# A change to a kernel

A Trainium2 kernel in Tile. Each change is traced through the code before it is run; then its result is given, and at the end why.

## The inputs

From the reference program:

~~~python
kernel_name = 'mk_conv_preact_d2_conv_nhwc32_4b165c'
def setup_inputs(seed: int = 0):
    np.random.seed(seed)
    _w = jnp.asarray
    def _rec_inputs():
        import jax
        import jax.numpy as jnp
        _gk = jax.random.key(seed)
        x = -0.0002928 + 1 * jax.random.normal(jax.random.fold_in(_gk, 1), (16, 256, 32, 32), jnp.float32)
        return x
    x = _rec_inputs()
    def _L0_conv_setup():
        import jax, jax.numpy as jnp
        import numpy as np
        B, C, W, H = (16, 256, 32, 32)
        HEADS = 4
        key = jax.random.key(seed)
        ks = jax.random.split(key, 9)
        d = C // HEADS
        return {'x': jax.random.normal(ks[0], (B, C, W, H), jnp.float32), 'Wq': jax.random.normal(ks[1], (C, C), jnp.float32) * 0.05, 'bq': jax.random.normal(ks[2], (C,), jnp.float32) * 0.05, 'Wk': jax.random.normal(ks[3], (C, C), jnp.float32) * 0.05, 'bk': jax.random.normal(ks[4], (C,), jnp.float32) * 0.05, 'Wv': jax.random.normal(ks[5], (C, C), jnp.float32) * 0.05, 'bv': jax.random.normal(ks[6], (C,), jnp.float32) * 0.05, 'rel_h': jax.random.normal(ks[7], (1, HEADS, d, 1, H), jnp.float32), 'rel_w': jax.random.normal(ks[8], (1, HEADS, d, W, 1), jnp.float32)}
    _L0_conv_all = _L0_conv_setup()
    _L0_conv_in = {k: v for k, v in _L0_conv_all.items() if k in ('Wq', 'bq', 'Wk', 'bk', 'Wv', 'bv', 'rel_h', 'rel_w', )}
    del _L0_conv_all
    def _L1_conv_setup():
        import jax, jax.numpy as jnp
        import numpy as np
        B, C, W, H = (16, 256, 32, 32)
        HEADS = 4
        key = jax.random.key(seed)
        ks = jax.random.split(key, 9)
        d = C // HEADS
        return {'x': jax.random.normal(ks[0], (B, C, W, H), jnp.float32), 'Wq': jax.random.normal(ks[1], (C, C), jnp.float32) * 0.05, 'bq': jax.random.normal(ks[2], (C,), jnp.float32) * 0.05, 'Wk': jax.random.normal(ks[3], (C, C), jnp.float32) * 0.05, 'bk': jax.random.normal(ks[4], (C,), jnp.float32) * 0.05, 'Wv': jax.random.normal(ks[5], (C, C), jnp.float32) * 0.05, 'bv': jax.random.normal(ks[6], (C,), jnp.float32) * 0.05, 'rel_h': jax.random.normal(ks[7], (1, HEADS, d, 1, H), jnp.float32), 'rel_w': jax.random.normal(ks[8], (1, HEADS, d, W, 1), jnp.float32)}
    _L1_conv_all = _L1_conv_setup()
    _L1_conv_in = {k: v for k, v in _L1_conv_all.items() if k in ('Wq', 'bq', 'Wk', 'bk', 'Wv', 'bv', 'rel_h', 'rel_w', )}
    del _L1_conv_all
    return {
        "x": x,
        "L0_conv_Wq": _L0_conv_in["Wq"],
        "L0_conv_bq": _L0_conv_in["bq"],
        "L0_conv_Wk": _L0_conv_in["Wk"],
        "L0_conv_bk": _L0_conv_in["bk"],
        "L0_conv_Wv": _L0_conv_in["Wv"],
        "L0_conv_bv": _L0_conv_in["bv"],
        "L0_conv_rel_h": _L0_conv_in["rel_h"],
        "L0_conv_rel_w": _L0_conv_in["rel_w"],
        "L1_conv_Wq": _L1_conv_in["Wq"],
        "L1_conv_bq": _L1_conv_in["bq"],
        "L1_conv_Wk": _L1_conv_in["Wk"],
        "L1_conv_bk": _L1_conv_in["bk"],
        "L1_conv_Wv": _L1_conv_in["Wv"],
        "L1_conv_bv": _L1_conv_in["bv"],
        "L1_conv_rel_h": _L1_conv_in["rel_h"],
        "L1_conv_rel_w": _L1_conv_in["rel_w"],
    }
~~~

## The kernel

This version passes the check below.

~~~python
from contextlib import ExitStack
from itertools import chain
import concourse.bass as bass
import concourse.tile as tile
from concourse import mybir
from concourse.masks import make_identity
from concourse._compat import with_exitstack
F32 = mybir.dt.float32
F32R = mybir.dt.float32r
I32 = mybir.dt.int32
AF = mybir.ActivationFunctionType
ALU = mybir.AluOpType
AX = mybir.AxisListType
SYNC = mybir.DependencyInfo(mybir.DependencyClass.Sync, mybir.DependencyReason.DATA)
P = 128
HALF = 512
G = 16
EPS = 1e-5
SHIFT = 36.0
DEN_LO = 1e-22
DEN_HI = 1e24
class Shape:
    def __init__(self, x, layers):
        self.B, self.C, self.W, self.H = x.shape
        self.N = self.W * self.H
        self.NL = len(layers)
        self.HEADS = layers[0]["rel_h"].shape[1]
        self.D = self.C // self.HEADS
        self.CC = self.C // P
        self.NT = self.N // P
        self.NH = self.N // HALF
        self.GT = self.H // G
        self.COUNT = self.C * self.W * self.GT
        assert (self.D, self.CC, self.NT, self.NH, self.NL) == (64, 2, 8, 2, 2)
def flat(ap):
    return ap.rearrange("p w h -> p (w h)")
def rows(t, h):
    return t.rearrange("p c (w h) -> p (c w) h", h=h)
@with_exitstack
def fast_path(ctx, tc, sh, x, layers, out, W, den_all, token):
    nc = tc.nc
    B, C, H, N, CC, NT, NH, D, GT = (
        sh.B, sh.C, sh.H, sh.N, sh.CC, sh.NT, sh.NH, sh.D, sh.GT
    )
    NL = sh.NL
    Q = NT // 2
    XH = HALF // H
    xpool = ctx.enter_context(tc.tile_pool(name="xpool", bufs=5))
    gnpool = ctx.enter_context(tc.tile_pool(name="gnpool", bufs=2))
    small = ctx.enter_context(tc.tile_pool(name="small", bufs=2))
    kqpool = ctx.enter_context(tc.tile_pool(name="kqpool", bufs=2))
    vpool = ctx.enter_context(tc.tile_pool(name="vpool", bufs=2))
    ppool = ctx.enter_context(tc.tile_pool(name="ppool", bufs=12))
    apool = ctx.enter_context(tc.tile_pool(name="apool", bufs=3))
    fpool = ctx.enter_context(tc.tile_pool(name="fpool", bufs=2))
    opool = ctx.enter_context(tc.tile_pool(name="opool", bufs=2))
    dpool = ctx.enter_context(tc.tile_pool(name="dpool", bufs=2, space=bass.MemoryType.DRAM))
    ps_s = ctx.enter_context(tc.tile_pool(name="ps_s", bufs=1, space=bass.MemoryType.PSUM))
    xt = {}
    def load_x(b):
        xt[b] = xpool.tile([P, CC, N], F32, tag="x", name=f"x_{b}")
        for cc in range(CC):
            nc.sync.dma_start(xt[b][:, cc, :], flat(x[b, cc * P : (cc + 1) * P]))
    def load_raw(name, parts):
        raw = ppool.tile([P, 2, HALF], F32, tag="p", name=name)
        for a, (l, part) in enumerate(parts):
            nc.sync.dma_start(
                raw[:, a, :].rearrange("p (oc c) -> p oc c", c=C),
                layers[l][part].rearrange("(oc p) c -> p oc c", p=P),
            )
        return raw, parts
    def transposed(tag, raw, parts):
        ps = psum2(tag, raw.name + "_t")
        for a in range(2):
            for cc in range(CC):
                for oc in range(CC):
                    nc.tensor.transpose(
                        ps[:, a, cc * C + oc * P : cc * C + (oc + 1) * P],
                        raw[:, a, oc * C + cc * P : oc * C + (cc + 1) * P],
                        W.ident,
                    )
        for a, (l, part) in enumerate(parts):
            w = {"Wq": W.wq, "Wk": W.wk, "Wv": W.wv}[part][l]
            nc.scalar.copy(w.rearrange("p a c -> p (a c)"), ps[:, a, :])
    units = [(b, 0) for b in range(3)]
    for b in range(3, B):
        units += [(b - 3, 1), (b, 0)]
    units += [(b, 1) for b in range(B - 3, B)]
    NU = len(units)
    ks, qs, abt, vts, xns = {}, {}, {}, {}, {}
    def psum2(tag, name):
        return ps_s.tile([P, 2, HALF], F32, tag=tag, name=name)
    QUARTERS = slice(0, D), slice(D, P)
    LO, HI = QUARTERS
    BANKS = ((LO, 0), (HI, 1)), ((LO, 1), (HI, 0))
    def stretches(products):
        done = []
        def word():
            if len(done) == 1:
                done.append(nc.gpsimd.memset(token, 0.0).ins)
                tc.add_manual_dep(done[1], done[0].name, SYNC, reason="first stretch done")
        def of(t):
            if t == 1:
                word()
            for ins in products(t):
                if t == 0:
                    done[:] = [ins.ins]
                elif len(done) == 2:
                    tc.add_manual_dep(ins.ins, done.pop().name, SYNC, reason="second stretch")
        of.word = word
        return of
    reds, negs, sums, rss = {}, {}, {}, {}
    def grouped(t, g):
        return t.rearrange("p c (w g t) -> p g (c w) t", g=G, t=GT)[:, g]
    def of_group(u, g, func, into, **bias):
        junk = small.tile([P, CC * sh.W, GT], F32, tag="junk", name=f"junk_{u}_{g}")
        nc.scalar.activation(
            junk, grouped(xt[units[u][0]], g), func, accum_out=into[:, g : g + 1], **bias
        )
    def norm_sums(u, gs):
        if u not in reds:
            reds[u] = small.tile([P, G], F32, tag="red", name=f"red_{u}")
        for g in gs:
            of_group(u, g, AF.Identity, reds[u])
    def zeroed(tag, name):
        pm = psum2(tag, name)[:, 0, :G]
        nc.vector.memset(pm, 0.0)
        return pm
    def mean_of_rows(pm, red):
        def products(t):
            for c in QUARTERS:
                yield nc.tensor.matmul(
                    pm[c, :], W.avg[QUARTERS[t], :D], red[QUARTERS[t], :],
                    start=False, stop=True, skip_group_check=True,
                )
        return stretches(products)
    def norm_mean(u, pm):
        def out_of_psum():
            negs[u] = small.tile([P, G], F32, tag="neg", name=f"neg_{u}")
            nc.scalar.mul(negs[u], pm, -1.0)
            sums[u] = small.tile([P, G], F32, tag="sum", name=f"sum_{u}")
        return mean_of_rows(pm, reds.pop(u)), out_of_psum
    def norm_squares(u, gs):
        for g in gs:
            of_group(u, g, AF.Square, sums[u], bias=negs[u][:, g : g + 1])
    def norm_var(u, pm):
        def out_of_psum():
            var = small.tile([P, G], F32, tag="var", name=f"var_{u}")
            nc.scalar.activation(var, pm, AF.Identity, bias=W.eps)
            rstd = small.tile([P, G], F32, tag="rstd", name=f"rstd_{u}")
            nc.gpsimd.tensor_tensor(rstd, var, W.mhalf[:, :G], ALU.pow)
            shift = small.tile([P, G], F32, tag="nshift", name=f"nshift_{u}")
            nc.gpsimd.tensor_tensor(shift, negs.pop(u), rstd, ALU.mult)
            rss[u] = (rstd, shift)
            xns[u] = gnpool.tile([P, CC, N], F32, tag="gn", name=f"xn_{u}")
        return mean_of_rows(pm, sums.pop(u)), out_of_psum
    def norm_apply(u, gs):
        rstd, shift = rss[u]
        for g in gs:
            nc.scalar.activation(
                grouped(xns[u], g),
                grouped(xt[units[u][0]], g),
                AF.Identity,
                bias=shift[:, g : g + 1],
                scale=rstd[:, g : g + 1],
            )
    def project(u, pr, which, pk):
        l = units[u][1]
        w, bias = (W.wk, W.bk) if which == "k" else (W.wq, W.bq)
        def products(t):
            for cc in range(CC):
                for rs, nh in BANKS[t]:
                    for h, c in enumerate(QUARTERS):
                        c0 = pr * P + h * D
                        yield nc.tensor.matmul(
                            pk[c, nh, :],
                            w[l][rs, cc, c0 : c0 + D],
                            xns[u][rs, cc, nh * HALF : (nh + 1) * HALF],
                            start=(t == 0 and cc == 0),
                            stop=(t == 1 and cc == CC - 1),
                            skip_group_check=True,
                        )
        def out_of_psum():
            t = kqpool.tile([P, N], F32, tag=which, name=f"{which}_{u}_{pr}")
            nc.scalar.activation(
                t.rearrange("p (a n) -> p a n", a=NH), pk, AF.Identity, bias=bias[l][:, pr : pr + 1]
            )
            (ks if which == "k" else qs)[u, pr] = t
        return stretches(products), out_of_psum
    def values(u, g, pv):
        l = units[u][1]
        if g == 0:
            vts[u] = vpool.tile([P, NT, C], F32, tag="v", name=f"v_{u}")
        pv = pv.rearrange("p a (b c) -> p a b c", c=C)
        def products(t):
            for i in range(2):
                for cc in range(CC):
                    for rs, a in BANKS[t]:
                        for x, c in enumerate(QUARTERS):
                            j0 = (4 * g + 2 * a + i) * P + x * D
                            yield nc.tensor.matmul(
                                pv[c, a, i, :],
                                xns[u][rs, cc, j0 : j0 + D],
                                W.wv[l][rs, cc, :],
                                start=(t == 0 and cc == 0 and i == 0),
                                stop=(t == 1 and cc == CC - 1 and i == 1),
                                skip_group_check=True,
                            )
        def out_of_psum():
            nc.scalar.copy(
                vts[u][:, 4 * g : 4 * g + 4, :].rearrange("p (a b) c -> p a b c", a=2), pv
            )
        return stretches(products), out_of_psum
    def positions(u, pr, pa):
        l = units[u][1]
        pa = pa.rearrange("p h (e r) -> p h e r", r=D)
        def products(t):
            if t == 1:
                return
            for j in range(NT):
                for rs, h in BANKS[0]:
                    for x, c in enumerate(QUARTERS):
                        j0 = j * P + x * D
                        yield nc.tensor.matmul(
                            pa[c, h, j, :],
                            qs[u, pr][rs, j0 : j0 + D],
                            W.rel[l][rs, pr, :],
                            start=(j == 0),
                            stop=(j == NT - 1),
                            skip_group_check=True,
                        )
        def out_of_psum():
            abt[u, pr] = kqpool.tile([P, 2, NT, D], F32, tag="abt", name=f"abt_{u}_{pr}")
            nc.scalar.copy(abt[u, pr], pa)
        return stretches(products), out_of_psum
    seeds, probs, accs, outs = {}, {}, {}, {}
    def seed(blk, j, tag):
        u, pr, half = blk
        ps = psum2(tag, f"ps_{u}_{pr}_{half}_{j}")
        ab = abt[u, pr][:, :, j, :]
        nc.vector.tensor_tensor(
            ps.rearrange("p h (w y) -> p h w y", y=H),
            ab[:, :, :H].unsqueeze(2).to_broadcast([P, 2, XH, H]),
            ab[:, :, H + half * XH : H + (half + 1) * XH]
            .unsqueeze(3)
            .to_broadcast([P, 2, XH, H]),
            ALU.add,
        )
        seeds[blk, j] = ps
    def scores(blk, j):
        u, pr, half = blk
        ps = seeds.pop((blk, j))
        for h, hs in enumerate(QUARTERS):
            for x, c in enumerate(QUARTERS):
                j0 = j * P + x * D
                nc.tensor.matmul(
                    ps[c, h, :],
                    ks[u, pr][hs, j0 : j0 + D],
                    qs[u, pr][hs, half * HALF : (half + 1) * HALF],
                    start=False,
                    stop=True,
                    skip_group_check=True,
                )
        p = ppool.tile([P, 2, HALF], F32, tag="p", name=f"p_{u}_{pr}_{half}_{j}")
        nc.scalar.activation(p, ps, AF.Exp, bias=W.shift)
        probs[blk, j] = p
    def add_up(blk, j):
        u, pr, half = blk
        if j == 0:
            return
        if j == 1:
            accs[blk] = apool.tile([P, 2, HALF], F32, tag="acc", name=f"acc_{u}_{pr}_{half}")
            nc.vector.tensor_tensor(accs[blk], probs[blk, 0], probs[blk, 1], ALU.add)
        else:
            nc.vector.tensor_tensor(accs[blk], accs[blk], probs[blk, j], ALU.add)
    QUART = HALF // 2
    def attend(blk, po):
        u, pr, half = blk
        def products(t):
            for j in range(NT):
                p = probs[blk, j]
                for rs, a in BANKS[t]:
                    for h, c in enumerate(QUARTERS):
                        c0 = pr * P + h * D
                        yield nc.tensor.matmul(
                            po[c, a, :QUART],
                            vts[u][rs, j, c0 : c0 + D],
                            p[rs, h, a * QUART : (a + 1) * QUART],
                            start=(t == 0 and j == 0),
                            stop=(t == 1 and j == NT - 1),
                            skip_group_check=True,
                        )
        return stretches(products)
    index, rdens = {}, {}
    def sums_of_p(two, po):
        R = P // 4
        for a in range(2):
            for x, blk in enumerate(two):
                for h in range(2):
                    r0 = (2 * x + h) * R
                    nc.tensor.matmul(
                        po[r0 : r0 + R, a, QUART:],
                        W.ones[:, :R],
                        accs[blk][:, h, a * QUART : (a + 1) * QUART],
                        start=True, stop=True, tile_position=(0, r0), skip_group_check=True,
                    )
    def take_out(blk, po):
        u, pr, half = blk
        if half == 0:
            outs[u, pr] = opool.tile([P, 3, HALF], F32, tag="od", name=f"od_{u}_{pr}")
            nc.scalar.copy(
                outs[u, pr][:, 0, :].rearrange("p (a n) -> p a n", a=2), po[:, :, :QUART]
            )
            return
        od = outs[u, pr]
        nc.scalar.copy(
            od[:, 1:3, :].rearrange("p z (a n) -> p z a n", a=2),
            po.rearrange("p a (z n) -> p z a n", z=2),
        )
        R = P // 4
        n = index[blk]
        for x in range(2):
            for h in range(2):
                r0 = (2 * x + h) * R
                nc.sync.dma_start(
                    den_all[h * D : (h + 1) * D, n - 1 + x, :], od[r0 : r0 + 1, 2, :]
                )
    def reciprocals(u, pr):
        n = index[u, pr, 0]
        r8 = fpool.tile([P, 2, 8], F32, tag="r8", name=f"r8_{u}_{pr}")
        nc.vector.reciprocal(r8, den_all[:, n : n + 2, :])
        rd = dpool.tile([2, 2, HALF], F32, tag="rd", name=f"rd_{u}_{pr}")
        for x in range(2):
            nc.sync.dma_start(rd[:, x, :].rearrange("h (a b) -> h a b", b=8), r8[:, x, :])
        rdens[u, pr] = opool.tile([P, 2, HALF], F32, tag="rden", name=f"rden_{u}_{pr}")
        for h in range(2):
            nc.sync.dma_start(
                rdens[u, pr][h * D : (h + 1) * D],
                rd[h : h + 1].to_broadcast([D, 2, HALF]),
            )
    def finish(u, pr):
        b, l = units[u]
        xs = xt[b][:, pr, :]
        o = outs.pop((u, pr))[:, 0:2, :].rearrange("p a n -> p (a n)")
        rden = rdens.pop((u, pr)).rearrange("p a n -> p (a n)")
        nc.vector.tensor_tensor(o, o, rden, ALU.mult)
        nc.vector.scalar_tensor_tensor(xs, o, W.bv[l][:, pr : pr + 1], xs, ALU.add, ALU.add)
        if l == NL - 1:
            nc.sync.dma_start(flat(out[b, pr * P : (pr + 1) * P]), xs)
    blocks = [(u, pr, half) for u in range(NU) for pr in range(CC) for half in range(NH)]
    for n, blk in enumerate(blocks):
        index[blk] = n
    BPU = CC * NH
    ring = ["b", "c", "a", "d"]
    def nothing(*_):
        return None
    def prepare(u, b):
        x, y = ring[3], ring[2]
        if b == 0:
            return (
                values(u, 1, psum2(x, f"pv_{u}_1")),
                project(u, 1, "q", psum2(y, f"pq_{u}_1")),
            )
        if b == 1:
            return (
                project(u, 1, "k", psum2(x, f"pk_{u}_1")),
                positions(u, 1, psum2(y, f"pa_{u}_1")),
            )
        u += 1
        if u == NU:
            return (nothing, nothing), (nothing, nothing)
        if b == 2:
            return (
                project(u, 0, "q", psum2(x, f"pq_{u}_0")),
                project(u, 0, "k", psum2(y, f"pk_{u}_0")),
            )
        return (
            values(u, 0, psum2(x, f"pv_{u}_0")),
            positions(u, 0, psum2(y, f"pa_{u}_0")),
        )
    def block(n):
        blk = blocks[n]
        u, b = divmod(n, BPU)
        half = blk[2]
        before = blocks[n - 2][:2] if half == 0 and n > 0 else None
        after = blocks[n + 1] if n + 1 < len(blocks) else None
        one, two = u + 1 < NU, u + 2 < NU
        pieces = u + 1 < NU or b < 2
        f0, f1, f2, f3 = ring
        if half == 1:
            add_up(blocks[n - 1], 7)
        for j in range(1, 4):
            scores(blk, j)
        if b == 2 and u + 3 < NU and units[u + 3][0] not in xt:
            load_x(units[u + 3][0])
        (first, first_out), (second, second_out) = prepare(u, b)
        first(0)
        if b == 0 and one:
            norm_apply(u + 1, range(0, 1))
        if b == 1 and two:
            norm_sums(u + 2, range(9, 11))
        seed(blk, 4, f1)
        scores(blk, 4)
        add_up(blk, 1)
        if half == 0:
            if before:
                reciprocals(*before)
            add_up(blk, 2)
        if b == 0 and one:
            norm_apply(u + 1, range(1, 5))
        if b == 1 and two:
            norm_sums(u + 2, range(11, 12))
        if b == 2 and two:
            norm_squares(u + 2, range(0, 5))
        second(0)
        if half == 1:
            second_out()
        first(1)
        first_out()
        seed(blk, 5, f0)
        scores(blk, 5)
        if half == 0:
            add_up(blk, 3)
            second(1)
            second_out()
        seed(blk, 6, f1)
        scores(blk, 6)
        if pieces and half == 0:
            ring[2:] = f3, f2
        seed(blk, 7, ring[2])
        scores(blk, 7)
        if half == 1:
            add_up(blk, 2)
            add_up(blk, 3)
        add_up(blk, 4)
        if after:
            seed(after, 0, f0)
        if before:
            finish(*before)
        if b == 0 and one:
            norm_apply(u + 1, range(5, 9))
        if b == 0 and two:
            norm_sums(u + 2, range(0, 2))
        if b == 1 and two:
            norm_sums(u + 2, range(12, G))
        if b == 1 and one:
            norm_apply(u + 1, range(9, 11))
        if b == 2 and two:
            norm_squares(u + 2, range(5, 11))
        po = psum2(ring[3], f"po_{n}")
        values_of_p = attend(blk, po)
        values_of_p(0)
        if two and half == 1:
            mean, mean_out = (norm_mean if b == 1 else norm_var)(u + 2, zeroed(f1, f"pm_{n}"))
            mean(0)
        if after:
            scores(after, 0)
        if two and half == 1:
            mean(1)
            values_of_p.word()
            mean_out()
        add_up(blk, 5)
        if half == 1:
            add_up(blk, 6)
            add_up(blk, 7)
        if after:
            for j in range(1, 4):
                seed(after, j, ring[j % 3])
        if half == 0:
            add_up(blk, 6)
        if b == 0 and two:
            norm_sums(u + 2, range(2, 9))
        if b == 1 and one:
            norm_apply(u + 1, range(11, G))
        if b == 2 and two:
            norm_squares(u + 2, range(11, G))
        values_of_p(1)
        if half == 1:
            sums_of_p(blocks[n - 1 : n + 1], po)
        take_out(blk, po)
    load_x(0)
    raw0 = load_raw("raw0", [(0, "Wq"), (0, "Wk")])
    W.load_rest(nc.scalar, 0)
    raw1 = load_raw("raw1", [(0, "Wv"), (1, "Wv")])
    load_x(1)
    raw2 = load_raw("raw2", [(1, "Wq"), (1, "Wk")])
    load_x(2)
    W.load_rest(nc.sync, 1)
    def by_group(t, g0=0, g1=G):
        return t.rearrange("p c (w g t) -> p (c w) g t", g=G, t=GT)[:, :, g0:g1, :]
    def spread(t, g0=0, g1=G):
        return (
            t[:, g0:g1].unsqueeze(1).unsqueeze(3).to_broadcast([P, CC * sh.W, g1 - g0, GT])
        )
    def reduced(u):
        red = small.tile([P, CC, G], F32, tag="first_red", name=f"first_red_{u}")
        for cc in range(CC):
            nc.vector.tensor_reduce(
                red[:, cc, :],
                xt[units[u][0]][:, cc, :].rearrange("p (w g t) -> p g w t", g=G, t=GT),
                AX.XY,
                ALU.add,
            )
        return red
    def first_mean(u, pm, red):
        for cc in range(CC):
            nc.tensor.matmul(pm, W.avg, red[:, cc, :], start=(cc == 0), stop=(cc == CC - 1))
        negs[u] = small.tile([P, G], F32, tag="neg", name=f"neg_{u}")
        nc.scalar.mul(negs[u], pm, -1.0)
        sums[u] = small.tile([P, G], F32, tag="sum", name=f"sum_{u}")
        xns[u] = gnpool.tile([P, CC, N], F32, tag="gn", name=f"xn_{u}")
    def centred(u, g0, g1):
        nc.vector.tensor_tensor(
            by_group(xns[u], g0, g1),
            by_group(xt[units[u][0]], g0, g1),
            spread(negs[u], g0, g1),
            ALU.add,
        )
    def first_var(u, pm, red):
        nc.tensor.matmul(pm, W.avg, red, start=True, stop=True)
        var = small.tile([P, G], F32, tag="var", name=f"var_{u}")
        nc.vector.tensor_scalar(var, pm, EPS, None, ALU.add)
        rstd = small.tile([P, G], F32, tag="rstd", name=f"rstd_{u}")
        nc.gpsimd.tensor_tensor(rstd, var, W.mhalf[:, :G], ALU.pow)
        shift = small.tile([P, G], F32, tag="nshift", name=f"nshift_{u}")
        nc.gpsimd.tensor_tensor(shift, negs[u], rstd, ALU.mult)
        rss[u] = (rstd, shift)
    G1, G2 = G // 2 + 1, G // 4 + 1
    transposed("a", *raw0)
    transposed("b", *raw1)
    pm0 = psum2("c", "pm_0")
    first_mean(0, pm0[:, 0, :G], reduced(0))
    norm_squares(0, range(G1))
    centred(0, G1, G)
    sq = ppool.tile([P, 2, HALF], F32, tag="p", name="first_sq_0")
    sq = sq.rearrange("p a n -> p (a n)")[:, : CC * sh.W * (G - G1) * GT].rearrange(
        "p (w g t) -> p w g t", g=G - G1, t=GT
    )
    nc.vector.tensor_tensor(sq, by_group(xns[0], G1), by_group(xns[0], G1), ALU.mult)
    nc.vector.tensor_reduce(
        sums[0][:, G1:], sq.rearrange("p w g t -> p g w t"), AX.XY, ALU.add
    )
    first_var(0, pm0[:, 1, :G], sums.pop(0))
    transposed("a", *raw2)
    pm1 = psum2("d", "pm_1")
    first_mean(1, pm1[:, 0, :G], reduced(1))
    centred(0, G2, G1)
    norm_apply(0, range(G2))
    nc.vector.tensor_tensor(
        by_group(xns[0], G2), by_group(xns[0], G2), spread(rss[0][0], G2), ALU.mult
    )
    (q, q_out), (k, k_out) = (
        project(0, 0, which, psum2(tag, f"p{which}_0_0")) for which, tag in (("q", "b"), ("k", "c"))
    )
    q(0)
    k(0)
    q(1)
    q_out()
    k(1)
    k_out()
    centred(1, 0, G)
    red = small.tile([P, CC, G], F32, tag="first_red", name="first_sums_1")
    for cc in range(CC):
        sq = ppool.tile([P, 2, HALF], F32, tag="p", name=f"first_sq_1{cc}")
        sq = sq.rearrange("p a n -> p (a n)")
        nc.vector.tensor_tensor(sq, xns[1][:, cc, :], xns[1][:, cc, :], ALU.mult)
        nc.vector.tensor_reduce(
            red[:, cc, :], sq.rearrange("p (w g t) -> p g w t", g=G, t=GT), AX.XY, ALU.add
        )
    nc.vector.tensor_tensor(sums[1], red[:, 0, :], red[:, 1, :], ALU.add)
    ab, ab_out = positions(0, 0, psum2("a", "pa_0_0"))
    ab(0)
    ab_out()
    first_var(1, pm1[:, 1, :G], sums.pop(1))
    for j in range(3):
        seed(blocks[0], j, ring[j])
    v, v_out = values(0, 0, psum2("d", "pv_0_0"))
    v(0)
    scores(blocks[0], 0)
    v(1)
    v_out()
    seed(blocks[0], 3, ring[0])
    for n in range(len(blocks)):
        block(n)
    reciprocals(*blocks[-1][:2])
    finish(*blocks[-1][:2])
@with_exitstack
def general_path(ctx, tc, sh, x, layers, out, W):
    nc = tc.nc
    C, H, N, CC, NT, NH, D, GT, HEADS = (
        sh.C, sh.H, sh.N, sh.CC, sh.NT, sh.NH, sh.D, sh.GT, sh.HEADS
    )
    one = ctx.enter_context(tc.tile_pool(name="g_one", bufs=1))
    gn = ctx.enter_context(tc.tile_pool(name="g_gn", bufs=2))
    work = ctx.enter_context(tc.tile_pool(name="g_work", bufs=2))
    pp = ctx.enter_context(tc.tile_pool(name="g_p", bufs=5))
    ps2 = ctx.enter_context(tc.tile_pool(name="g_ps", bufs=2, space=bass.MemoryType.PSUM))
    ps1 = ctx.enter_context(tc.tile_pool(name="g_pt", bufs=2, space=bass.MemoryType.PSUM))
    pso = ctx.enter_context(tc.tile_pool(name="g_po", bufs=2, space=bass.MemoryType.PSUM))
    rel = []
    for l, lw in enumerate(layers):
        rel_l = one.tile([P, CC, N], F32, tag=f"rel{l}", name=f"g_rel{l}")
        for hd in range(HEADS):
            r0, pr = (hd % 2) * D, hd // 2
            rh = work.tile([P, H], F32, tag="rh", name=f"g_rh{l}{hd}")
            rw = work.tile([P, sh.W], F32, tag="rw", name=f"g_rw{l}{hd}")
            nc.sync.dma_start(rh[r0 : r0 + D], lw["rel_h"][0, hd].rearrange("d x y -> d (x y)"))
            nc.sync.dma_start(rw[r0 : r0 + D], lw["rel_w"][0, hd].rearrange("d x y -> d (x y)"))
            nc.vector.tensor_tensor(
                rel_l[r0 : r0 + D, pr, :].rearrange("p (w y) -> p w y", y=H),
                rh[r0 : r0 + D].unsqueeze(1).to_broadcast([D, sh.W, H]),
                rw[r0 : r0 + D].unsqueeze(2).to_broadcast([D, sh.W, H]),
                ALU.add,
            )
        rel.append(rel_l)
    def group_mean(src, name):
        red = work.tile([P, CC, G], F32, tag="red", name=f"g_red{name}")
        for cc in range(CC):
            nc.vector.tensor_reduce(
                red[:, cc, :],
                src[:, cc, :].rearrange("p (w g t) -> p g w t", g=G, t=GT),
                AX.XY,
                ALU.add,
            )
        pm = ps1.tile([P, HALF], F32, tag="t", name=f"g_pm{name}")
        for cc in range(CC):
            nc.tensor.matmul(
                pm[:, :G], W.avg, red[:, cc, :], start=(cc == 0), stop=(cc == CC - 1)
            )
        return pm[:, :G].unsqueeze(2).to_broadcast([P, G, GT])
    def per_column(t):
        return t.unsqueeze(1).to_broadcast([P, CC * sh.W, H])
    def layer(xb, l):
        pm = group_mean(xb, f"m{l}")
        mean = work.tile([P, H], F32, tag="mean", name=f"g_mean{l}")
        nc.vector.tensor_copy(mean.rearrange("p (g t) -> p g t", t=GT), pm)
        xc = gn.tile([P, CC, N], F32, tag="gn", name=f"g_xc{l}")
        nc.gpsimd.tensor_tensor(rows(xc, H), rows(xb, H), per_column(mean), ALU.subtract)
        sq = gn.tile([P, CC, N], F32, tag="gn", name=f"g_sq{l}")
        nc.gpsimd.tensor_tensor(sq, xc, xc, ALU.mult)
        pv = group_mean(sq, f"v{l}")
        var = work.tile([P, H], F32, tag="var", name=f"g_var{l}")
        nc.vector.tensor_scalar(
            var.rearrange("p (g t) -> p g t", t=GT), pv, EPS, None, ALU.add
        )
        rstd = work.tile([P, H], F32, tag="rstd", name=f"g_rstd{l}")
        nc.gpsimd.tensor_tensor(rstd, var, W.mhalf, ALU.pow)
        nc.gpsimd.tensor_tensor(rows(xc, H), rows(xc, H), per_column(rstd), ALU.mult)
        vt = one.tile([P, NT, C], F32, tag="v", name=f"g_v{l}")
        for t in range(NT):
            pt = ps1.tile([P, HALF], F32, tag="t", name=f"g_pv{l}{t}")
            for cc in range(CC):
                nc.tensor.matmul(
                    pt[:, :C],
                    xc[:, cc, t * P : (t + 1) * P],
                    W.wv[l][:, cc, :],
                    start=(cc == 0),
                    stop=(cc == CC - 1),
                )
            nc.scalar.copy(vt[:, t, :], pt[:, :C])
        kq = {}
        for pr in range(CC):
            for which, w, bias in (("k", W.wk, W.bk), ("q", W.wq, W.bq)):
                pk = ps2.tile([P, NH, HALF], F32, tag="s", name=f"g_p{which}{l}{pr}")
                for nh in range(NH):
                    for cc in range(CC):
                        nc.tensor.matmul(
                            pk[:, nh, :],
                            w[l][:, cc, pr * P : (pr + 1) * P],
                            xc[:, cc, nh * HALF : (nh + 1) * HALF],
                            start=(cc == 0),
                            stop=(cc == CC - 1),
                        )
                t = one.tile([P, N], F32, tag=f"{which}{pr}", name=f"g_{which}{l}{pr}")
                nc.scalar.activation(
                    t.rearrange("p (a n) -> p a n", a=NH),
                    pk,
                    AF.Identity,
                    bias=bias[l][:, pr : pr + 1],
                )
                kq[which, pr] = t
        for hd in range(HEADS):
            for half in range(NH):
                block(xb, l, hd, half, kq, vt)
    def block(xb, l, hd, half, kq, vt):
        r0, pr = (hd % 2) * D, hd // 2
        rs = slice(r0, r0 + D)
        name = f"{l}_{hd}_{half}"
        ps_ = []
        for s in range(HALF // P):
            i0 = half * HALF + s * P
            ps = ps2.tile([P, NH, HALF], F32, tag="s", name=f"g_ps{name}_{s}")
            for nh in range(NH):
                jc = slice(nh * HALF, (nh + 1) * HALF)
                nc.tensor.matmul(
                    ps[:, nh, :], kq["q", pr][rs, i0 : i0 + P], kq["k", pr][rs, jc],
                    start=True, stop=False,
                )
                nc.tensor.matmul(
                    ps[:, nh, :], rel[l][rs, pr, i0 : i0 + P], kq["q", pr][rs, jc],
                    start=False, stop=True,
                )
            nmax = work.tile([P, 1], F32, tag="nmax", name=f"g_nmax{name}_{s}")
            nc.vector.tensor_reduce(nmax, ps, AX.XY, ALU.max, negate=True)
            p = pp.tile([P, N], F32, tag="p", name=f"g_p{name}_{s}")
            den = work.tile([P, 1], F32, tag="den", name=f"g_den{name}_{s}")
            nc.scalar.activation(
                p.rearrange("p (a n) -> p a n", a=NH), ps, AF.Exp, bias=nmax, accum_out=den
            )
            rden = work.tile([P, 1], F32, tag="rden", name=f"g_rden{name}_{s}")
            nc.vector.reciprocal(rden, den)
            nc.vector.tensor_scalar(p, p, rden, None, ALU.mult)
            ps_.append(p)
        po = pso.tile([P, HALF], F32, tag="o", name=f"g_po{name}")
        for j in range(NT):
            pt = ps1.tile([P, HALF], F32, tag="t", name=f"g_pt{name}_{j}")
            for s, p in enumerate(ps_):
                nc.tensor.transpose(
                    pt[:, s * P : (s + 1) * P], p[:, j * P : (j + 1) * P], W.ident
                )
            at = work.tile([P, HALF], F32, tag="at", name=f"g_at{name}_{j}")
            nc.vector.tensor_copy(at, pt)
            nc.tensor.matmul(
                po,
                vt[:, j, pr * P : (pr + 1) * P],
                at,
                start=(j == 0),
                stop=(j == NT - 1),
            )
        xs = xb[rs, pr, half * HALF : (half + 1) * HALF]
        nc.vector.scalar_tensor_tensor(
            xs, po[rs, :], W.bv[l][rs, pr : pr + 1], xs, ALU.add, ALU.add
        )
    with tc.For_i(0, sh.B, 1) as b:
        xb = one.tile([P, CC, N], F32, tag="x", name="g_x")
        for cc in range(CC):
            nc.sync.dma_start(
                xb[:, cc, :],
                x[bass.ds(b, 1), cc * P : (cc + 1) * P].rearrange("o p w h -> p (o w h)"),
            )
        for l in range(sh.NL):
            layer(xb, l)
        for cc in range(CC):
            nc.sync.dma_start(
                out[bass.ds(b, 1), cc * P : (cc + 1) * P].rearrange("o p w h -> p (o w h)"),
                xb[:, cc, :],
            )
class Weights:
    def __init__(self, tc, sh, layers, const):
        nc = tc.nc
        self.sh, self.layers = sh, layers
        def new(name, shape):
            return const.tile(shape, F32, tag=name, name=name)
        self.ident = new("ident", [P, P])
        make_identity(nc, self.ident)
        self.avg, self.ones = new("avg", [P, P]), new("ones", [P, P])
        self.mhalf, self.shift, self.eps = new("mhalf", [P, sh.H]), new("shift", [P, 1]), new("eps", [P, 1])
        for t, v in (
            (self.avg, 1.0 / sh.COUNT),
            (self.ones, 1.0),
            (self.mhalf, -0.5),
            (self.shift, -SHIFT),
            (self.eps, EPS),
        ):
            nc.vector.memset(t, v)
        both = range(len(layers))
        self.wq, self.wk, self.wv = (
            [new(f"{n}{l}", [P, sh.CC, sh.C]) for l in both] for n in ("Wq", "Wk", "Wv")
        )
        self.bq, self.bk, self.bv = (
            [new(f"{n}{l}", [P, sh.CC]) for l in both] for n in ("bq", "bk", "bv")
        )
        self.rel = [new(f"rel{l}", [P, sh.CC, sh.D]) for l in both]
    def load_rest(self, queue, l):
        lw, D, H = self.layers[l], self.sh.D, self.sh.H
        for hd in range(self.sh.HEADS):
            r0, pr = (hd % 2) * D, hd // 2
            for c0, part in ((0, "rel_h"), (H, "rel_w")):
                queue.dma_start(
                    self.rel[l][r0 : r0 + D, pr, c0 : c0 + H],
                    lw[part][0, hd].rearrange("d x y -> d (x y)"),
                )
            if hd == 0:
                for name in ("bq", "bk", "bv"):
                    queue.dma_start(
                        getattr(self, name)[l], lw[name].rearrange("(cc p) -> p cc", p=P)
                    )
@with_exitstack
def kernel_body(
    ctx: ExitStack,
    tc: tile.TileContext,
    x: bass.AP,
    layers: list,
    out: bass.AP,
):
    nc = tc.nc
    sh = Shape(x, layers)
    const = ctx.enter_context(tc.tile_pool(name="const", bufs=1))
    nblk = sh.NL * sh.B * sh.CC * sh.NH
    den_all = const.tile([P, nblk, 8], F32, tag="den_all", name="den_all")
    token = const.tile([1, 1], F32, tag="token", name="token")
    with tc.manual_schedule():
        W = Weights(tc, sh, layers, const)
        fast_path(tc, sh, x, layers, out, W, den_all, token)
    with ExitStack() as s:
        pool = s.enter_context(tc.tile_pool(name="chk", bufs=1))
        psum = s.enter_context(
            tc.tile_pool(name="chk_ps", bufs=1, space=bass.MemoryType.PSUM)
        )
        flatden = den_all.rearrange("p n e -> p (n e)")
        low = pool.tile([P, nblk * 8], F32, tag="low", name="low")
        nc.vector.tensor_scalar(low, flatden, DEN_LO, None, ALU.is_ge)
        good = pool.tile([P, nblk * 8], F32, tag="good", name="good")
        nc.vector.scalar_tensor_tensor(good, flatden, DEN_HI, low, ALU.is_le, ALU.mult)
        cnt = pool.tile([P, 1], F32, tag="cnt", name="cnt")
        nc.vector.tensor_reduce(cnt, good, AX.X, ALU.min)
        pc = psum.tile([P, 1], F32, tag="pc", name="pc")
        nc.tensor.matmul(pc[0:1, :], cnt, W.ones[:, 0:1], start=True, stop=True)
        flag = const.tile([1, 1], I32, tag="flag", name="flag")
        nc.vector.tensor_copy(flag, pc[0:1, :])
    ok = nc.values_load(flag[0:1, 0:1], min_val=0, max_val=P)
    with tc.If(ok < P):
        general_path(tc, sh, x, layers, out, W)
_PARTS = ["Wq", "bq", "Wk", "bk", "Wv", "bv", "rel_h", "rel_w"]
def kernel(**inputs):
    import numpy as _np
    import concourse.bacc as _bacc
    import concourse.tile as _tile
    from concourse import mybir as _mybir
    from concourse.bass_utils import run_bass_kernel_spmd as _run
    nc = _bacc.Bacc("TRN2", target_bir_lowering=False, num_devices=1)
    arrays = {}
    def given(name):
        a = _np.ascontiguousarray(inputs[name])
        arrays[f"in_{name}_dram"] = a
        return nc.dram_tensor(
            f"in_{name}_dram", a.shape, _mybir.dt.from_np(a.dtype), kind="ExternalInput"
        ).ap()
    x = given("x")
    layers = [{p: given(f"L{i}_conv_{p}") for p in _PARTS} for i in range(2)]
    out = nc.dram_tensor("out_0_dram", x.shape, _mybir.dt.float32, kind="ExternalOutput").ap()
    with _tile.TileContext(nc) as tc:
        kernel_body(tc, x, layers, out)
    r = _run(nc, [arrays], core_ids=[0])
    return r.results[0]["out_0_dram"]
~~~

## The check

Each version is built for the chip and then run in the instruction-level simulator with its race detector on. The run must end, and the outputs must be finite and agree with the reference within bounds. A version can fail by a data race, a semaphore race, a deadlock, NaN or inf, wrong values, a read of memory that it has not written, or a refusal by the build. The simulator fills memory that was never written with NaN and refuses most reads of bytes that still belong to an earlier tile. Tile gives a tile its slot at its first write; tiles of one tag take their slots in the order in which the code first writes them, while other ready work may be reordered; a deadlock over slots is found when the kernel is built.

## Change 1, to the kernel above

~~~diff
--- before.py
+++ after.py
@@ -37,7 +37,7 @@
 def rows(t, h):
     return t.rearrange("p c (w h) -> p (c w) h", h=h)
 @with_exitstack
-def fast_path(ctx, tc, sh, x, layers, out, W, den_all, token):
+def fast_path(ctx, tc, sh, x, layers, out, W, den_all, token, good, flag):
     nc = tc.nc
     B, C, H, N, CC, NT, NH, D, GT = (
         sh.B, sh.C, sh.H, sh.N, sh.CC, sh.NT, sh.NH, sh.D, sh.GT
@@ -247,20 +247,36 @@
             ALU.add,
         )
         seeds[blk, j] = ps
-    def scores(blk, j):
+    wide = {}
+    def widen(u, pr):
+        r = W.rel[units[u][1]][:, pr, :]
+        t = gnpool.tile([P, CC, N], F32, tag="gn", name=f"wide_{u}_{pr}")[:, 0, :]
+        nc.vector.tensor_tensor(
+            t.rearrange("p (w y) -> p w y", y=H),
+            r[:, :H].unsqueeze(1).to_broadcast([P, sh.W, H]),
+            r[:, H:].unsqueeze(2).to_broadcast([P, sh.W, H]),
+            ALU.add,
+        )
+        wide[u, pr] = t
+    def scores(blk, j, tag=None):
         u, pr, half = blk
-        ps = seeds.pop((blk, j))
-        for h, hs in enumerate(QUARTERS):
-            for x, c in enumerate(QUARTERS):
+        ps = psum2(tag, f"ps_{u}_{pr}_{half}_{j}") if tag else seeds.pop((blk, j))
+        columns = slice(half * HALF, (half + 1) * HALF)
+        for x, c in enumerate(QUARTERS):
+            for h, hs in enumerate(QUARTERS):
                 j0 = j * P + x * D
-                nc.tensor.matmul(
-                    ps[c, h, :],
-                    ks[u, pr][hs, j0 : j0 + D],
-                    qs[u, pr][hs, half * HALF : (half + 1) * HALF],
-                    start=False,
-                    stop=True,
-                    skip_group_check=True,
-                )
+                terms = [(ks[u, pr], qs[u, pr])]
+                if tag:
+                    terms = [(qs[u, pr], wide[u, pr])] + terms
+                for i, (a, b) in enumerate(terms):
+                    nc.tensor.matmul(
+                        ps[c, h, :],
+                        a[hs, j0 : j0 + D],
+                        b[hs, columns],
+                        start=bool(tag) and i == 0,
+                        stop=i == len(terms) - 1,
+                        skip_group_check=True,
+                    )
         p = ppool.tile([P, 2, HALF], F32, tag="p", name=f"p_{u}_{pr}_{half}_{j}")
         nc.scalar.activation(p, ps, AF.Exp, bias=W.shift)
         probs[blk, j] = p
@@ -317,26 +333,27 @@
             od[:, 1:3, :].rearrange("p z (a n) -> p z a n", a=2),
             po.rearrange("p a (z n) -> p z a n", z=2),
         )
+        keep_sums(od, index[blk] - 1, 2)
+    def keep_sums(od, n, count):
         R = P // 4
-        n = index[blk]
-        for x in range(2):
+        for x in range(count):
             for h in range(2):
                 r0 = (2 * x + h) * R
                 nc.sync.dma_start(
-                    den_all[h * D : (h + 1) * D, n - 1 + x, :], od[r0 : r0 + 1, 2, :]
+                    den_all[h * D : (h + 1) * D, n + x, :], od[r0 : r0 + 1, 2, :]
                 )
-    def reciprocals(u, pr):
+    def reciprocals(u, pr, count=2):
         n = index[u, pr, 0]
         r8 = fpool.tile([P, 2, 8], F32, tag="r8", name=f"r8_{u}_{pr}")
-        nc.vector.reciprocal(r8, den_all[:, n : n + 2, :])
+        nc.vector.reciprocal(r8[:, :count, :], den_all[:, n : n + count, :])
         rd = dpool.tile([2, 2, HALF], F32, tag="rd", name=f"rd_{u}_{pr}")
-        for x in range(2):
+        for x in range(count):
             nc.sync.dma_start(rd[:, x, :].rearrange("h (a b) -> h a b", b=8), r8[:, x, :])
         rdens[u, pr] = opool.tile([P, 2, HALF], F32, tag="rden", name=f"rden_{u}_{pr}")
         for h in range(2):
             nc.sync.dma_start(
-                rdens[u, pr][h * D : (h + 1) * D],
-                rd[h : h + 1].to_broadcast([D, 2, HALF]),
+                rdens[u, pr][h * D : (h + 1) * D, :count, :],
+                rd[h : h + 1, :count, :].to_broadcast([D, count, HALF]),
             )
     def finish(u, pr):
         b, l = units[u]
@@ -347,10 +364,39 @@
         nc.vector.scalar_tensor_tensor(xs, o, W.bv[l][:, pr : pr + 1], xs, ALU.add, ALU.add)
         if l == NL - 1:
             nc.sync.dma_start(flat(out[b, pr * P : (pr + 1) * P]), xs)
+    def finish_half(u, pr, half, o, rden):
+        b, l = units[u]
+        columns = slice(half * HALF, (half + 1) * HALF)
+        xs = xt[b][:, pr, columns]
+        y = outs[u, pr][:, half, :]
+        nc.vector.tensor_tensor(y, o, rden, ALU.mult)
+        nc.vector.scalar_tensor_tensor(xs, y, W.bv[l][:, pr : pr + 1], xs, ALU.add, ALU.add)
+        nc.sync.dma_start(flat(out[b, pr * P : (pr + 1) * P])[:, columns], xs)
+    def in_range(den, i):
+        t = small.tile([P, den.shape[-1]], F32, tag=f"range{i}", name=f"range{i}")
+        nc.vector.tensor_scalar(t, den, DEN_LO, None, ALU.is_ge)
+        nc.vector.scalar_tensor_tensor(t, den, DEN_HI, t, ALU.is_le, ALU.mult)
+        nc.vector.tensor_reduce(good[:, i : i + 1], t, AX.X, ALU.min)
+    def sums_on_rows(acc, pd):
+        for h, c in enumerate(QUARTERS):
+            nc.tensor.matmul(
+                pd[c, 0, :], W.ones[:, :D], acc[:, h, :],
+                start=True, stop=True, skip_group_check=True,
+            )
+    def sums_on_columns(acc, pd):
+        for h in range(2):
+            for e in range(HALF // P):
+                nc.tensor.matmul(
+                    pd[:, 1, 4 * h + e : 4 * h + e + 1],
+                    acc[:, h, e * P : (e + 1) * P],
+                    W.ones[:, :1],
+                    start=True, stop=True, skip_group_check=True,
+                )
     blocks = [(u, pr, half) for u in range(NU) for pr in range(CC) for half in range(NH)]
     for n, blk in enumerate(blocks):
         index[blk] = n
     BPU = CC * NH
+    pos = {}
     ring = ["b", "c", "a", "d"]
     def nothing(*_):
         return None
@@ -386,7 +432,11 @@
         after = blocks[n + 1] if n + 1 < len(blocks) else None
         one, two = u + 1 < NU, u + 2 < NU
         pieces = u + 1 < NU or b < 2
+        if u + 1 == NU and b == 1:
+            widen(u, 1)
         f0, f1, f2, f3 = ring
+        if not pieces:
+            return block_without_pieces(n, half)
         if half == 1:
             add_up(blocks[n - 1], 7)
         for j in range(1, 4):
@@ -425,7 +475,7 @@
             second_out()
         seed(blk, 6, f1)
         scores(blk, 6)
-        if pieces and half == 0:
+        if half == 0:
             ring[2:] = f3, f2
         seed(blk, 7, ring[2])
         scores(blk, 7)
@@ -478,6 +528,64 @@
         if half == 1:
             sums_of_p(blocks[n - 1 : n + 1], po)
         take_out(blk, po)
+    flatden = den_all.rearrange("p n e -> p (n e)")
+    def block_without_pieces(n, half):
+        blk = blocks[n]
+        u, pr, _ = blk
+        f0, f1, f2, f3 = ring
+        if half == 1:
+            add_up(blocks[n - 1], 7)
+        for j in range(1, 4):
+            scores(blk, j)
+        if half == 1:
+            po = pos[n - 1]
+            sums_of_p(blocks[n - 1 : n], po)
+            nc.scalar.copy(
+                outs[u, pr][:D, 2, :].rearrange("p (a n) -> p a n", a=2), po[:D, :, QUART:]
+            )
+            keep_sums(outs[u, pr], n - 1, 1)
+        add_up(blk, 1)
+        seed(blk, 7, f2)
+        add_up(blk, 2)
+        reciprocals(*(blocks[n - 2][:2] if half == 0 else (u, pr, 1)))
+        add_up(blk, 3)
+        for j, tag in ((4, f1), (5, f0), (6, f1)):
+            scores(blk, j, tag)
+        scores(blk, 7)
+        add_up(blk, 4)
+        if half == 0:
+            seed(blocks[n + 1], 0, f0)
+            finish(*blocks[n - 2][:2])
+            in_range(flatden[:, : 8 * (n - 2)], 0)
+        po = pos[n] = psum2(f3, f"po_{n}")
+        values_of_p = attend(blk, po)
+        values_of_p(0)
+        if half == 0:
+            scores(blocks[n + 1], 0)
+        for j in (5, 6):
+            add_up(blk, j)
+        if half == 0:
+            for j in range(1, 4):
+                seed(blocks[n + 1], j, ring[j % 3])
+            values_of_p(1)
+            take_out(blk, po)
+            return
+        add_up(blk, 7)
+        acc = accs.pop(blk)
+        pd = psum2(f0, "pd")
+        sums_on_rows(acc, pd)
+        values_of_p(1)
+        sums_on_columns(acc, pd)
+        finish_half(u, pr, 0, outs[u, pr][:, 0, :], rdens[u, pr][:, 0, :])
+        rden = rdens[u, pr][:, 1, :]
+        nc.vector.reciprocal(rden, pd[:, 0, :])
+        finish_half(u, pr, 1, po[:, :, :QUART], rden)
+        in_range(flatden[:, 8 * (n - 3) : 8 * n], 1)
+        in_range(pd[:, 1, :8], 2)
+        nc.vector.tensor_reduce(good[:, 3:4], good[:, 0:3], AX.X, ALU.min)
+        pc = psum2(f1, "pc")[0:1, 0, 0:1]
+        nc.tensor.matmul(pc, good[:, 3:4], W.ones[:, 0:1], start=True, stop=True)
+        nc.vector.tensor_copy(flag, pc)
     load_x(0)
     raw0 = load_raw("raw0", [(0, "Wq"), (0, "Wk")])
     W.load_rest(nc.scalar, 0)
@@ -582,8 +690,6 @@
     seed(blocks[0], 3, ring[0])
     for n in range(len(blocks)):
         block(n)
-    reciprocals(*blocks[-1][:2])
-    finish(*blocks[-1][:2])
 @with_exitstack
 def general_path(ctx, tc, sh, x, layers, out, W):
     nc = tc.nc
@@ -799,25 +905,11 @@
     nblk = sh.NL * sh.B * sh.CC * sh.NH
     den_all = const.tile([P, nblk, 8], F32, tag="den_all", name="den_all")
     token = const.tile([1, 1], F32, tag="token", name="token")
+    good = const.tile([P, 4], F32, tag="good", name="good")
+    flag = const.tile([1, 1], I32, tag="flag", name="flag")
     with tc.manual_schedule():
         W = Weights(tc, sh, layers, const)
-        fast_path(tc, sh, x, layers, out, W, den_all, token)
-    with ExitStack() as s:
-        pool = s.enter_context(tc.tile_pool(name="chk", bufs=1))
-        psum = s.enter_context(
-            tc.tile_pool(name="chk_ps", bufs=1, space=bass.MemoryType.PSUM)
-        )
-        flatden = den_all.rearrange("p n e -> p (n e)")
-        low = pool.tile([P, nblk * 8], F32, tag="low", name="low")
-        nc.vector.tensor_scalar(low, flatden, DEN_LO, None, ALU.is_ge)
-        good = pool.tile([P, nblk * 8], F32, tag="good", name="good")
-        nc.vector.scalar_tensor_tensor(good, flatden, DEN_HI, low, ALU.is_le, ALU.mult)
-        cnt = pool.tile([P, 1], F32, tag="cnt", name="cnt")
-        nc.vector.tensor_reduce(cnt, good, AX.X, ALU.min)
-        pc = psum.tile([P, 1], F32, tag="pc", name="pc")
-        nc.tensor.matmul(pc[0:1, :], cnt, W.ones[:, 0:1], start=True, stop=True)
-        flag = const.tile([1, 1], I32, tag="flag", name="flag")
-        nc.vector.tensor_copy(flag, pc[0:1, :])
+        fast_path(tc, sh, x, layers, out, W, den_all, token, good, flag)
     ok = nc.values_load(flag[0:1, 0:1], min_val=0, max_val=P)
     with tc.If(ok < P):
         general_path(tc, sh, x, layers, out, W)
~~~

### Trace

1. Hunks in order.
- `fast_path` gains `good` [128,4] and `flag` [1,1] I32.
- `widen`: a new tag "gn" tile; `scores` gains `tag`, with a fresh PSUM tile, two matmuls per position, and the x and h loops swapped.
- - `reciprocals` gains `count`, and the new `keep_sums` has it too; they touch `den_all`, `r8`, `rd`, `rden`.
- New `finish_half`, `in_range` (tags `range0..2`), `sums_on_rows`, `sums_on_columns`.
- `pos`; `widen(u, 1)` at block 125; blocks 126 and 127 go to `block_without_pieces`.
- Ring swap loses `pieces and`.
- `block_without_pieces`: PSUM tags f0..f3, `pd`, `pc`, `flag`.
- Final `reciprocals`/`finish` and the `chk` pools removed.

2. Counts. NU = 32, BPU = 4, 128 blocks. `pieces` is false only for u = 31, b = 2, 3: n = 126 (pr 1, half 0) and n = 127 (pr 1, half 1). Those return before the swap line, so `if half == 0` swaps in the same blocks as before.

3. Slot for `wide_31_1`. Tag "gn" has 2 slots. `xn_30` is last read by block 121's `project(30,1,"k")`; `xn_31` is still read in block 125. The new tile takes the slot of `xn_30`, already free. SBUF growth: `range0` is 8·124·4 = 3968 bytes per buffer, `range1` 96, `range2` 32; the total is not formed here.

4. Values of the tagged `scores`. The seed adds ab[j, y] + ab[j, H + w], with ab = q_j · rel. `wide[d, w·32+y] = rel_h[d,y] + rel_w[d,w]`, and the first term is `qs[hs, j0:j0+D]` against `wide[hs, columns]`, the same sum. `start=True` on term 0 clears bank h on the 64 partitions of c; term 1 adds. The other x writes other quadrants, the other h another bank, so no open group loses its bits. `qs[31,1]` was written in block 124, `ks[31,1]` in block 125.

5. Loop swap in `scores`. The Trainium skill, "PSUM — Partial Sum Buffer", warns that different row tiles writing one bank and quadrant collide. Row tile `hs` = LO always writes bank 0 and HI bank 1, as `ps[c, h, :]` pairs h with hs. The order (x0,h0),(x0,h1),(x1,h0),(x1,h1) keeps that pairing. The tile's slot release orders it behind earlier users of the tag.

6. Written-bits under later seeds. In 126: `ps_4`, `ps_6` on f1 and `ps_5` on f0 write all 512 columns of both banks on all partitions, leaving every bit set. `seed(127,0,f0)`, `seed(127,1,f1)`, `seed(127,2,f2)`, `seed(127,3,f0)` therefore accumulate. `seed(blk,7,f2)` follows `scores(blk,2)` on f2, whose matmuls set all bits. Each seed is written after the `scores` that frees its one slot: 127's j=3 on f0 after `scores(127,0)`.

7. Block 127, late sums for 126. `add_up(126,7)` completes `accs[126]`; `po = pos[126]` on f3 is live, since block 127's `sums_of_p` and copy still access it. `sums_of_p` with one block: x = 0, r0 = 0 and 32, partitions 0..63, columns 256..511 of both banks. The copy reads `po[:D,:,QUART:]` into `od[:64,2,:]`; `keep_sums(od,126,1)` reads rows 0 and 32 and fills `den_all[:,126,:]`. All bytes are written. `reciprocals(31,1,1)`: n = 126; `r8[:, :1]`, `rd[:,0,:]` and `rdens[:, :1]` are written and read on that half only. Slot for `rden_31_1`: the two-slot tag held `rden_30_1` (finished at 124) and `rden_31_0` (finished at 126).

8. `den_all` reads. `in_range(flatden[:, :992], 0)` at 126 covers blocks 0..123, written by 123's `take_out`. At 127, columns 992..1015 cover 124..126; 124 and 125 come from block 125. Block 127's column is never written and never read. `good` columns 0, 1, 2 are written before the reduce into column 3.

9. `pd` on f0, after `scores(127,5,f0)`. `sums_on_rows`: `W.ones[:, :64]` with K = 128 writes bank 0, 64 partitions per head, all 512 columns. `sums_on_columns` writes bank 1, columns 0..7, M = 128, each `start=True, stop=True`; clearing bits leaves the data. Both use all 128 rows, one row tile. `reciprocal(rden, pd[:,0,:])` and `in_range(pd[:,1,:8], 2)` have one PSUM input each; `scalar_tensor_tensor(t, den, DEN_HI, t, ...)` takes `den` from PSUM and `t` from SBUF. Between these, `values_of_p(1)` calls `word()` and keeps its manual dependency on stretch 0.

10. `finish_half(u, pr, 0, ...)`: `y` and `o` are `outs[:,0,:]`, shape [128,512], written by 126's `take_out`; `rdens[:,0,:]` is [128,512]. In place, shapes equal. The DMA writes `out[15,128:256]` columns 0..511.

11. `finish_half(u, pr, 1, po[:, :, :QUART], rden)`. Here `o` has shape [128,2,256], with a bank step of 512 between the two runs, so it cannot flatten. `y = outs[u,pr][:,1,:]` and `rden = rdens[u,pr][:,1,:]` are [128,512]. The instruction `nc.vector.tensor_tensor(y, o, rden, ALU.mult)` has 512 elements per partition on each operand, but different shapes. Does the builder demand equal shapes or only equal counts? The builder's lines are left out, and the Trainium skill does not say. The skill, "DVE: scalar operands, raw-bit mode, write accounting and state across instructions", requires that the writes match the destination's count exactly: 512 against 512. The printed kernel holds a DMA with unequal shapes (`den_all[64 rows, n, 8]` from `od[1 row, 512]`), which is no evidence for a vector operand. In stream order, element a·256+i of `o` is query column a·256+i of the half, matching `p[rs,h,a*QUART:...]` and `pd[:,0,:]` columns. One PSUM input only, fp32. By count and order the instruction is right; refusal for shape stays open.

12. Removed block. The `chk` pools carried only Tile-made waits. `pc` on f1 follows `scores(127,6,f1)`; the matmul `good[:,3:4]` [128,1] against `W.ones[:,0:1]` gives 128 when all are in range; `flag` is written before `values_load`. The final `finish` is replaced by the two halves; `finish(31,0)` runs at 126 after `reciprocals(31,0)`, both layer 1 with output DMA.

13. Slots of tag "p" (12). In 127, probs of 126 are all released by `add_up(126,7)` and its `values_of_p(1)`, both earlier in code; 127 holds 8. At 126, 8 plus `p` of (127,0) is 9. Tag "acc" (3): 124 and 125 are released by block 125's sums, leaving 126 and 127. `po_127` waits for the copy out of `po_126`, issued earlier.

14. Weighing. No slot cycle, unwritten read, row-tile collision or wrong index follows from the printed lines. The riskiest new memory access is the late read `po[:D, :, QUART:]` of `po_126`, closed by `sums_of_p(blocks[n - 1 : n], po)` writing partitions 0..63. The remaining possible fault is a build refusal of the [128,2,256] operand against [128,512] in step 11, which rests on unseen builder code; a smaller one is SBUF space for `range0`. The forecast is a pass.

Verdict before the run: it passes the check (chance of passing: 62 in 100).

### Result

The version passed the check. It also gave the right result on a Trainium2 chip.

## Why change 1 passed

A near version read memory that it had not written, or went out of bounds:

~~~text
RuntimeError: Attempt to read data for psum tensor po_126_29627 (id: 1465) accessed memory that's potentially conflicting with
  - po_125_29452 (line 92, id: 1456)
~~~

From that version to this one:

~~~diff
--- before.py
+++ after.py
@@ -542,5 +542,5 @@
             sums_of_p(blocks[n - 1 : n], po)
             nc.scalar.copy(
-                outs[u, pr][:, 2, :].rearrange("p (a n) -> p a n", a=2), po[:, :, QUART:]
+                outs[u, pr][:D, 2, :].rearrange("p (a n) -> p a n", a=2), po[:D, :, QUART:]
             )
             keep_sums(outs[u, pr], n - 1, 1)
~~~

The exposed access is block 127's late copy out of `po_126`. `sums_of_p(blocks[n - 1 : n], po)` gets one block, so x = 0 only. With R = 32, r0 is 0 and 32, and columns 256..511 of both banks are written on partitions 0..63 only. Block 126's `attend` wrote only `po[c, a, :QUART]`. The copy `po[:D, :, QUART:]` reads exactly the written 64 partitions, and `keep_sums(outs[u, pr], n - 1, 1)` uses only rows 0 and 32.

The near version copies `po[:, :, QUART:]`, which adds partitions 64..127. `po_125` and `po_126` share the one slot of tag `ring[3]`: block 125 has half 1 and block 126 returns before the swap, so the tag does not change. Block 125's two-block `sums_of_p` last wrote those bytes, hence the message naming `po_126` against `po_125`. The rule is the check's, shown in the message: most reads of bytes that still belong to an earlier tile are refused, this copy's among them.

On half 1, `take_out` reads columns `QUART:` on all 128 partitions in the passing code. It is protected there by `sums_of_p(blocks[n - 1 : n + 1], po)`, which writes r0 = 0, 32, 64 and 96.

The near version's extra rows feed nothing, so it would likely be harmless on the chip (not run).

The trace in hindsight. Step 7 decided it: r0 = 0 and 32, partitions 0..63, matched to `po[:D,:,QUART:]`. Step 14 named this as the riskiest access, and it is the line where the near version failed.

Step 8 is false in "covers blocks 0..123, written by 123's `take_out`". That call writes columns 122 and 123 only; each odd block's `take_out` writes its own pair. All are written before block 126, so the finding stands.

Step 11 rested on left-out builder lines, and step 3 left the SBUF total unformed. The pass settles both doubts: the [128,2,256] operand against [128,512] builds and gives right values, on the chip too, and `range0` fits.

To carry over. When a helper that fills a shared PSUM tile is called with fewer items than before, recount the partitions and columns it now writes, and check that no read of that tile takes in bytes that are no longer written.
